# A change to a kernel

A Trainium2 kernel in Tile. Each change is traced through the code before it is run; then its result is given, and at the end why.

## The inputs

From the reference program:

~~~python
kernel_name = 'mk_cond_resid_d2_seqx_r4_6b83bc'
~~~

The reference program's inputs, by name, type and shape:

~~~text
x: float32 [16, 256, 256]
cond_8: float32 [16, 8]
L0_cond_W_up: float32 [8, 512, 256]
L0_cond_b_up: float32 [8, 512]
L0_cond_W_gate: float32 [8, 512, 256]
L0_cond_b_gate: float32 [8, 512]
L0_cond_W_down: float32 [8, 256, 512]
L0_cond_b_down: float32 [8, 256]
L1_cond_skill_gate: float32 [8, 256, 1024]
L1_cond_skill_up: float32 [8, 256, 1024]
L1_cond_skill_down: float32 [8, 1024, 256]
L1_cond_shared_gate: float32 [256, 1024]
L1_cond_shared_up: float32 [256, 1024]
L1_cond_shared_down: float32 [1024, 256]
~~~

## The kernel

This version passes the check below.

~~~python
from contextlib import ExitStack
import concourse.bass as bass
import concourse.tile as tile
from concourse import mybir
from concourse._compat import with_exitstack
F32 = mybir.dt.float32
I32 = mybir.dt.int32
AF = mybir.ActivationFunctionType
ALU = mybir.AluOpType
AX = mybir.AxisListType
FLT_MAX = 3.4028234663852886e38
B, S, D, E = 16, 256, 256, 8
H0, H1 = 512, 1024
P = 128
KD = D // P
K0 = H0 // P
KP = H1 // P // 2
NPR = B // 2
NA = 2 * B
NP2 = (NA - E) // 2
N2 = 2 * S
W0 = KD * H0
OG = W0 + 2 * K0 + KD
F0 = OG + W0
SCALE = 1.0 / 12
SPINS = 6
STEPS = (
    ("X", "A11", "B11"),
    ("Y", "A12", "B21"),
    ("X", "S2", "T2"),
    ("Q", "S1", "nT1"),
    ("X", "nS3", "nT3"),
    ("Y", "A22", "nT4"),
    ("Q", "nS4", "B22"),
)
OPENS = (True, True, False, True, False, True, False)
A_AT = {"A11": 0, "A12": 1, "A21": 2, "A22": 3}
S_AT = {"S1": 0, "S2": 1, "nS3": 2, "nS4": 3}
C11, C21, C12, C22 = range(4)
B_AT = {"B11": 0, "B21": 1, "T2": 2, "B22": 3, "nT1": 4, "nT3": 5, "nT4": 6}
UP, SINGLE_UP = 2, 8
@with_exitstack
def kernel_body(
    ctx: ExitStack,
    tc: tile.TileContext,
    x: bass.AP,
    cond: bass.AP,
    w0: bass.AP,
    w0d: bass.AP,
    wq: bass.AP,
    wd: bass.AP,
    out: bass.AP,
):
    nc = tc.nc
    SP, POOL = mybir.EngineType.SP, mybir.EngineType.Pool
    ctx.enter_context(tc.manual_schedule())
    const = ctx.enter_context(tc.tile_pool(name="const", bufs=1))
    wp = ctx.enter_context(tc.tile_pool(name="wp", bufs=2))
    work = ctx.enter_context(tc.tile_pool(name="work", bufs=2))
    dram = ctx.enter_context(tc.tile_pool(name="dram", bufs=1, space=bass.MemoryType.DRAM))
    ps = ctx.enter_context(tc.tile_pool(name="ps", bufs=2, space=bass.MemoryType.PSUM))
    x1d = dram.tile([B, P, KD, S], F32, name="x1d")
    def bank(tag, name):
        return ps.tile([P, N2], F32, tag=tag, name=name, bufs=1 if tag in "AB" else 2)
    def square(name):
        return work.tile([P, NA, NA], F32, tag="bt", name=name, bufs=7)
    lg = const.tile([P, B, E], F32, name="lg")
    nc.sync.dma_start(lg.rearrange("p b e -> p (b e)"), cond.partition_broadcast(P))
    def x_load(pr):
        t = work.tile([P, KD, N2], F32, tag="x0", name=f"x_{pr}", bufs=3)
        nc.sync.dma_start(t, x[pr])
        return t
    xs = {0: x_load(0)}
    idle = work.tile([P, N2], F32, tag="cp", name="idle", bufs=6)
    nc.vector.memset(idle, 1.0)
    spin = bank("Y", "spin")
    for _ in range(SPINS):
        nc.tensor.matmul(spin, lhsT=idle[:, :P], rhs=idle, start=True, stop=True)
    em8 = const.tile([P, E], F32, name="em8")
    for e in range(E):
        nc.vector.memset(em8[:, e : e + 1], float(e - E))
    em8b = em8.unsqueeze(1).to_broadcast([P, B, E])
    num = const.tile([P, NA], F32, name="num")
    for i in range(NA):
        nc.gpsimd.memset(num[:, i : i + 1], float(i))
    def over_experts(t):
        return t.unsqueeze(2).to_broadcast([P, B, E])
    ats = const.tile([P, NA], F32, name="ats")
    idx1 = const.tile([P, B], I32, name="idx1")
    def as_index(dst, src, shift, most):
        nc.vector.tensor_scalar(dst, src, float(shift), float(most), ALU.add, ALU.min)
    def first_largest(t, k):
        m = const.tile([P, B], F32, name=f"m_{k}")
        nc.vector.tensor_reduce(m, t, AX.X, ALU.max)
        cand = const.tile([P, B, E], F32, name=f"cand_{k}")
        nc.vector.tensor_tensor(cand, t, over_experts(m), ALU.is_equal)
        nc.vector.tensor_tensor(cand, cand, em8b, ALU.mult)
        at = ats[:, bass.ts(k, B)]
        nc.vector.tensor_reduce(at, cand, AX.X, ALU.min)
        return m, at
    m1, at1 = first_largest(lg, 0)
    as_index(idx1, at1, E, E - 1)
    exs_i = const.tile([P, NA], I32, name="exs_i")
    bs_i = const.tile([P, NA], I32, name="bs_i")
    wsort = const.tile([P, NA], F32, name="wsort")
    nwsort = const.tile([P, NA], F32, name="nwsort")
    def choices():
        hot = [const.tile([P, B, E], F32, name=f"hot_{k}") for k in range(2)]
        nc.vector.tensor_tensor(hot[0], em8b, over_experts(at1), ALU.is_equal)
        lg2 = const.tile([P, B, E], F32, name="lg2")
        nc.vector.tensor_scalar(lg2, hot[0], -2.0, 1.0, ALU.mult, ALU.add)
        nc.vector.scalar_tensor_tensor(lg2, lg2, FLT_MAX, lg, ALU.mult, ALU.min)
        _, at2 = first_largest(lg2, 1)
        nc.vector.tensor_tensor(hot[1], em8b, over_experts(at2), ALU.is_equal)
        nc.vector.tensor_scalar(ats, ats, float(-E), -1.0, ALU.max, ALU.min)
        rw = const.tile([P, B, E], F32, name="rw")
        nc.vector.tensor_tensor(rw, lg, over_experts(m1), ALU.subtract)
        nc.scalar.activation(rw, rw, AF.Exp)
        tot = const.tile([P, B], F32, name="tot")
        nc.vector.tensor_reduce(tot, rw, AX.X, ALU.add)
        nc.vector.reciprocal(tot, tot)
        nc.vector.tensor_tensor(rw, rw, over_experts(tot), ALU.mult)
        wts = const.tile([P, 2, B], F32, name="wts")
        for k in range(2):
            nc.vector.tensor_tensor(hot[k], rw, hot[k], ALU.mult)
            nc.vector.tensor_reduce(wts[:, k, :], hot[k], AX.X, ALU.add)
        den = const.tile([P, B], F32, name="den")
        nc.vector.tensor_tensor(den, wts[:, 0, :], wts[:, 1, :], ALU.add)
        nc.vector.reciprocal(den, den)
        wsc = const.tile([P, 2, B], F32, name="wsc")
        for k in range(2):
            nc.vector.tensor_tensor(wts[:, k, :], wts[:, k, :], den, ALU.mult)
        nc.vector.tensor_scalar(wsc, wts, SCALE, None, ALU.mult)
        nc.vector.scalar_tensor_tensor(wts, wts, 1.0 - SCALE, wsc, ALU.mult, ALU.add)
        return wts.rearrange("p k b -> p (k b)")
    def rows_of(t):
        return t.unsqueeze(2).to_broadcast([P, NA, NA])
    def cols_of(t):
        return t.unsqueeze(1).to_broadcast([P, NA, NA])
    def small(name):
        return const.tile([P, NA], F32, name=name)
    def order_of_work(wts):
        tt, red = nc.vector.tensor_tensor, nc.vector.tensor_reduce
        ab = square("ab")
        rank, count, base, left, pos, t = map(small, ("rank", "count", "base", "left", "pos", "t"))
        paired = small("paired")
        tt(ab, rows_of(ats), cols_of(ats), ALU.is_equal)
        yield
        red(count, ab, AX.X, ALU.add)
        yield
        low = square("low")
        tt(low, rows_of(num), cols_of(num), ALU.is_gt)
        yield
        tt(ab, ab, low, ALU.mult)
        yield
        red(rank, ab, AX.X, ALU.add)
        yield
        ci = const.tile([P, NA], I32, name="ci")
        nc.vector.tensor_copy(ci, count)
        nc.vector.tensor_single_scalar(ci, ci, -2, ALU.bitwise_and)
        nc.vector.tensor_copy(count, ci)
        tt(paired, rank, count, ALU.is_lt)
        yield
        tt(ab, rows_of(ats), cols_of(ats), ALU.is_gt)
        yield
        tt(ab, ab, cols_of(paired), ALU.mult)
        yield
        red(base, ab, AX.X, ALU.add)
        yield
        tt(base, base, rank, ALU.add)
        nc.vector.tensor_scalar(left, paired, -1.0, 1.0, ALU.mult, ALU.add)
        tt(low, low, cols_of(left), ALU.mult)
        yield
        red(t, low, AX.X, ALU.add)
        yield
        n_paired = const.tile([P, 1], F32, name="n_paired")
        red(n_paired, paired, AX.X, ALU.add)
        yield
        nc.vector.tensor_scalar(t, t, n_paired, None, ALU.add)
        tt(base, base, t, ALU.subtract)
        tt(base, base, paired, ALU.mult)
        yield
        tt(pos, base, t, ALU.add)
        at = square("at")
        tt(at, rows_of(num), cols_of(pos), ALU.is_equal)
        yield
        def sorted_(dst, v):
            got = square("got")
            tt(got, at, v, ALU.mult)
            red(dst, got, AX.X, ALU.add)
        sorted_(t, cols_of(ats))
        yield
        as_index(exs_i, t, E, E - 1)
        nb = num[:, :B].unsqueeze(1).unsqueeze(1).to_broadcast([P, NA, 2, B])
        got = square("got")
        tt(got.rearrange("p s (k b) -> p s k b", k=2), at.rearrange("p s (k b) -> p s k b", k=2), nb, ALU.mult)
        yield
        red(t, got, AX.X, ALU.add)
        yield
        as_index(bs_i, t, 0, B - 1)
        sorted_(wsort, cols_of(wts))
        yield
        nc.vector.tensor_scalar(nwsort, wsort, -1.0, None, ALU.mult)
    def held(t, i, most, engine=SP):
        return nc.values_load(
            t[0:1, i : i + 1],
            engines=[engine],
            min_val=0,
            max_val=most,
            skip_runtime_bounds_check_because="held between 0 and the largest index when it is made",
        )
    def l0_load(b):
        e = held(idx1, b, E - 1)
        w = work.tile([P, F0], F32, tag="c", name=f"w0_{b}")
        src = w0[bass.ds(e, 1)].rearrange("e p f -> (e p) f")
        for lo, hi in ((0, OG), (OG, F0)):
            nc.sync.dma_start(w[:, lo:hi], src[:, lo:hi])
        wdn = wp.tile([P, W0], F32, tag="d", name=f"w0d_{b}")
        nc.sync.dma_start(wdn, w0d[bass.ds(e, 1)].rearrange("e p f -> (e p) f"))
        return w, wdn
    def l0_up(b, w):
        pr, cols = b // 2, bass.ts(b % 2, S)
        wup = w[:, 0:W0].rearrange("p (c h) -> p c h", c=KD)
        wgt = w[:, OG:F0].rearrange("p (c h) -> p c h", c=KD)
        bu = w[:, W0 : W0 + K0]
        bg = w[:, W0 + K0 : W0 + 2 * K0]
        hid = work.tile([P, K0, S], F32, tag="bt", name=f"hid_{b}", bufs=7)
        for hh in range(K0 // 2):
            pu = bank("X", f"pu_{b}_{hh}").rearrange("p (j s) -> p j s", j=2)
            pg = bank("Q", f"pg_{b}_{hh}").rearrange("p (j s) -> p j s", j=2)
            for dst, wt in ((pu, wup), (pg, wgt)):
                for j in range(2):
                    for c in range(KD):
                        nc.tensor.matmul(
                            dst[:, j, :],
                            lhsT=wt[:, c, bass.ts(2 * hh + j, P)],
                            rhs=xs[pr][:, c, cols],
                            start=(c == 0),
                            stop=(c == KD - 1),
                        )
            for _ in range(2):
                next(order, None)
            sil = work.tile([P, 2, S], F32, tag="cp", name=f"sil_{b}_{hh}", bufs=6)
            for j in range(2):
                h = 2 * hh + j
                nc.scalar.activation(
                    sil[:, j, :], pu[:, j, :], AF.Silu, bias=bu[:, h : h + 1]
                )
                nc.vector.scalar_tensor_tensor(
                    hid[:, h, :], pg[:, j, :], bg[:, h : h + 1], sil[:, j, :],
                    ALU.add, ALU.mult,
                )
        return hid
    def l0_down(b, w, wdn, hid):
        pr, cols = b // 2, bass.ts(b % 2, S)
        wdn = wdn.rearrange("p (c d) -> p c d", c=K0)
        bd = w[:, W0 + 2 * K0 : OG]
        for c in range(KD):
            po = bank("AB"[c], f"po0_{b}_{c}")
            for h in range(K0):
                nc.tensor.matmul(
                    po[:, :S],
                    lhsT=wdn[:, h, bass.ts(c, P)],
                    rhs=hid[:, h, :],
                    start=(h == 0),
                    stop=(h == K0 - 1),
                )
            xv = xs[pr][:, c, cols]
            nc.vector.scalar_tensor_tensor(
                xv, po[:, :S], bd[:, c : c + 1], xv, ALU.add, ALU.add
            )
        nc.gpsimd.dma_start(x1d[b], xs[pr][:, :, cols])
        nc.gpsimd.dma_start(out[b], xs[pr][:, :, cols])
    class Unit:
        def __init__(self, n, experts=None, batches=None, at=None):
            self.n, self.at = n, at
            self.fixed_expert, self.fixed_batches = experts, batches
            self.width = 1 if at is not None and at >= 2 * NP2 else 2
            self.q, self.s = {}, {}
        def expert(self):
            if self.fixed_expert is not None:
                return self.fixed_expert
            if not hasattr(self, "e"):
                self.e = held(exs_i, self.at, E - 1)
            return self.e
        def batch(self, t, engine=SP):
            if self.fixed_batches is not None:
                return self.fixed_batches[t]
            return held(bs_i, self.at + t, B - 1, engine)
        def weight(self, t, sign=1):
            if self.at is None:
                return None
            v = wsort if sign > 0 else nwsort
            return v[:, self.at + t : self.at + t + 1]
        def load_q(self, j):
            t = wp.tile([P, 2, 4, P], F32, tag="q", name=f"q_{self.n}_{j}", bufs=6)
            src = wq[bass.ds(self.expert(), 1), j].rearrange("e p f -> (e p) f")
            nc.sync.dma_start(t.rearrange("p m k h -> p (m k h)"), src)
            self.q[j] = t
        def load_d(self):
            t = wp.tile([P, 4, KP, P], F32, tag="d", name=f"d_{self.n}")
            src = wd[bass.ds(self.expert(), 1)].rearrange("e p f -> (e p) f")
            nc.sync.dma_start(t.rearrange("p k j h -> p (k j h)"), src)
            self.d = t
        def load_x(self):
            t = work.tile([P, 7, S], F32, tag="xt", name=f"xt_{self.n}")
            for i in range(self.width):
                src = x1d[bass.ds(self.batch(i), 1)].rearrange("b p c s -> (b p) c s")
                nc.sync.dma_start(t[:, 2 * i : 2 * i + 2, :], src)
            self.xt = t
        def sums_x(self):
            if self.width == 2:
                self.sums_b(self.xt)
                self.x = {n: self.xt[:, i, :] for n, i in B_AT.items()}
        @staticmethod
        def sums_b(t):
            tt = nc.vector.tensor_tensor
            tt(t[:, 4:6, :], t[:, 0:3:2, :], t[:, 2:4, :], ALU.subtract)
            tt(t[:, 2, :], t[:, C22, :], t[:, 4, :], ALU.add)
            tt(t[:, 6, :], t[:, C21, :], t[:, 2, :], ALU.subtract)
        @staticmethod
        def sums_a(a, s):
            tt = nc.gpsimd.tensor_tensor
            tt(s("S1"), a("A21"), a("A22"), ALU.add)
            tt(s("S2"), s("S1"), a("A11"), ALU.subtract)
            tt(s("nS3"), a("A21"), a("A11"), ALU.subtract)
            tt(s("nS4"), s("S2"), a("A12"), ALU.subtract)
        def sums_q(self, j):
            if self.width == 2:
                s = wp.tile([P, 2, 4, P], F32, tag="s", name=f"s_{self.n}_{j}", bufs=5)
                q = self.q[j]
                self.sums_a(lambda n: q[:, :, A_AT[n], :], lambda n: s[:, :, S_AT[n], :])
                self.s[j] = s
        def sums_d(self):
            if self.width == 2:
                s = wp.tile([P, 4, KP, P], F32, tag="ds", name=f"ds_{self.n}")
                d = self.d
                self.sums_a(lambda n: d[:, A_AT[n]], lambda n: s[:, S_AT[n]])
                self.ds = s
        def add_out(self, ys):
            first = None
            for t in range(self.width):
                dst = out[bass.ds(self.batch(t, POOL), 1)].rearrange("b p c s -> (b p) c s")
                ins = nc.gpsimd.dma_start(dst, ys[:, :, t, :], accum_op=ALU.add)
                first = first or ins
    class Pair(Unit):
        def start(self):
            self.banks, self.copies, self.c, self.acts = {}, {}, {}, []
        def copy(self, j, n):
            t = work.tile([P, N2], F32, tag="cp", name=f"{n}_{self.n}_{j}", bufs=6)
            nc.scalar.activation(t, self.banks["X", j], AF.Copy)
            self.copies[n, j] = t
        def combine(self, j, block, n, tag, op):
            nc.vector.tensor_tensor(
                self.c[j][:, block].rearrange("p m s -> p (m s)"),
                self.copies[n, j], self.banks[tag, j], op,
            )
        def up(self, j, k):
            tag, a, b = STEPS[k]
            if k == 0:
                self.c[j] = work.tile([P, 4, 2, S], F32, tag="c", name=f"c_{self.n}_{j}")
            if OPENS[k]:
                self.banks[tag, j] = bank(tag, f"{tag}_{self.n}_{j}_{k}")
            for m in range(2):
                nc.tensor.matmul(
                    self.banks[tag, j][:, bass.ts(m, S)],
                    lhsT=self.q[j][:, m, A_AT[a], :] if a in A_AT else self.s[j][:, m, S_AT[a], :],
                    rhs=self.x[b],
                    start=OPENS[k] and m == 0,
                    stop=True,
                    skip_group_check=True,
                )
            if k == 0:
                self.copy(j, "u1")
            elif k == 1:
                self.combine(j, C11, "u1", "Y", ALU.add)
            elif k == 2:
                self.copy(j, "u2")
            elif k == 4:
                self.copy(j, "u3")
                self.combine(j, C22, "u3", "Q", ALU.subtract)
            elif k == 5:
                self.combine(j, C21, "u3", "Y", ALU.add)
            elif k == 6:
                self.combine(j, C12, "u2", "Q", ALU.subtract)
        def act(self, j):
            c = self.c[j]
            nc.scalar.activation(c[:, :, 0, :], c[:, :, 0, :], AF.Gelu_apprx_tanh)
            t = work.tile([P, 7, S], F32, tag="bt", name=f"bt_{self.n}_{j}", bufs=7)
            nc.vector.tensor_tensor(t[:, 0:4, :], c[:, :, 0, :], c[:, :, 1, :], ALU.mult)
            self.acts.append(t)
        def act_sums(self, j):
            self.sums_b(self.acts[j])
        def down(self, k):
            tag, a, b = STEPS[k]
            if k == 0:
                self.ys = work.tile([P, KD, 2, S], F32, tag="ys", name=f"ys_{self.n}")
            if OPENS[k]:
                self.banks[tag] = bank({"X": "A", "Q": "B", "Y": "Y"}[tag], f"d{tag}_{self.n}_{k}")
            src = self.d[:, A_AT[a]] if a in A_AT else self.ds[:, S_AT[a]]
            d = self.banks[tag][:, :S]
            for j in range(KP):
                nc.tensor.matmul(
                    d,
                    lhsT=src[:, j, :],
                    rhs=self.acts[j][:, B_AT[b], :],
                    start=OPENS[k] and j == 0,
                    stop=j == KP - 1,
                    skip_group_check=True,
                )
            def early(block):
                t = work.tile([P, S], F32, tag="dz", name=f"dz_{self.n}_{block}", bufs=4)
                w = self.weight(block // 2)
                nc.scalar.activation(t, self.banks["X"][:, :S], AF.Copy, scale=1.0 if w is None else w)
                self.copies[block] = t
            def late(block, tag, sign):
                t, src = self.copies[block], self.banks[tag][:, :S]
                dst = self.ys[:, block % 2, block // 2, :]
                w = self.weight(block // 2, sign)
                if w is None:
                    nc.vector.tensor_tensor(dst, t, src, ALU.add if sign > 0 else ALU.subtract)
                else:
                    nc.vector.scalar_tensor_tensor(dst, src, w, t, ALU.mult, ALU.add)
            if k == 0:
                early(C11)
            elif k == 1:
                late(C11, "Y", 1)
            elif k == 2:
                early(C12)
            elif k == 4:
                early(C22)
                early(C21)
                late(C22, "Q", -1)
            elif k == 5:
                late(C21, "Y", 1)
            elif k == 6:
                late(C12, "Q", -1)
                self.add_out(self.ys)
        def run(self, line):
            self.start()
            for j in range(KP):
                line.quarter()
                line.main(UP, lambda j=j: self.up(j, 0))
                line.main(UP, lambda j=j: self.up(j, 1))
                for k in (2, 3, 4, 5):
                    line.main(UP, lambda j=j, k=k: self.up(j, k))
                line.later(2 * UP, lambda j=j: self.up(j, 6))
                line.later(3 * UP, lambda j=j: self.act(j))
                line.later(6 * UP, lambda j=j: self.act_sums(j))
            for k in range(7):
                line.later(18 + 6 * k, lambda k=k: self.down(k))
            line.later(18 + 6 * 7, lambda: None)
    class Single(Unit):
        def up(self, j):
            pg, pu = bank("X", f"pg_{self.n}_{j}"), bank("Q", f"pu_{self.n}_{j}")
            for m, dst in enumerate((pg, pu)):
                for half in range(2):
                    for c in range(KD):
                        nc.tensor.matmul(
                            dst[:, bass.ts(half, S)],
                            lhsT=self.q[j][:, m, 2 * half + c, :],
                            rhs=self.xt[:, c, :],
                            start=(c == 0),
                            stop=(c == KD - 1),
                        )
            gel = work.tile([P, N2], F32, tag="cp", name=f"gel_{self.n}_{j}", bufs=6)
            act = work.tile([P, N2], F32, tag="cp", name=f"act_{self.n}_{j}", bufs=6)
            nc.scalar.activation(gel, pg, AF.Gelu_apprx_tanh)
            nc.vector.tensor_tensor(act, gel, pu, ALU.mult)
            self.acts.append(act)
        def down(self, j):
            if j == 0:
                self.po = bank("Y", f"po_{self.n}")
            for half in range(2):
                for c in range(KD):
                    nc.tensor.matmul(
                        self.po[:, bass.ts(c, S)],
                        lhsT=self.d[:, 2 * c + half, j, :],
                        rhs=self.acts[j][:, bass.ts(half, S)],
                        start=(j == 0 and half == 0 and c == 0),
                        stop=(j == KP - 1 and half == 1),
                        skip_group_check=True,
                    )
            if j == KP - 1:
                ys = work.tile([P, KD, 1, S], F32, tag="ys", name=f"ys_{self.n}")
                nc.scalar.activation(
                    ys.rearrange("p c t s -> p (c t s)"), self.po, AF.Copy, scale=self.weight(0)
                )
                self.add_out(ys)
        def run(self, line):
            self.acts = []
            for j in range(KP):
                line.quarter()
                line.main(SINGLE_UP, lambda j=j: self.up(j))
                line.later(SINGLE_UP, lambda j=j: self.down(j))
            line.later(SINGLE_UP, lambda: None)
    units = [Pair(0, E, (0, 1))]
    units += [Pair(1 + i, at=2 * i) for i in range(NP2)]
    units += [Single(1 + NP2 + i, at=2 * NP2 + i) for i in range(NA - 2 * NP2)]
    units += [Pair(len(units) + i, E, (2 * i, 2 * i + 1)) for i in range(1, NPR)]
    quarters = [(u, j) for u in units for j in range(KP)]
    Q_AHEAD, S_AHEAD = 5, 3
    class Line:
        def __init__(self):
            self.clock, self.waiting, self.at = 0, [], -1
        def main(self, time, f):
            f()
            self.clock += time
            self.flush(self.clock)
        def later(self, after, f):
            self.waiting.append((self.clock + after, len(self.waiting), f))
        def flush(self, until):
            while True:
                due = [w for w in self.waiting if w[0] <= until]
                if not due:
                    return
                first = min(due, key=lambda w: w[0])
                self.waiting.remove(first)
                first[2]()
        def quarter(self):
            self.at += 1
            n, j = divmod(self.at, KP)
            if self.at + Q_AHEAD < len(quarters):
                u, i = quarters[self.at + Q_AHEAD]
                u.load_q(i)
            if self.at + S_AHEAD < len(quarters):
                u, i = quarters[self.at + S_AHEAD]
                u.sums_q(i)
            if n + 1 < len(units):
                if j == 1:
                    units[n + 1].load_x()
                if j == 3:
                    units[n + 1].sums_x()
            if j == 0 and n:
                units[n].load_d()
            if j == 2:
                units[n].sums_d()
    pending, order = None, iter(())
    for b in range(B):
        w, wdn = l0_load(b)
        if b % 2 == 0 and b // 2 + 1 < NPR:
            xs[b // 2 + 1] = x_load(b // 2 + 1)
        hid = l0_up(b, w)
        if pending is not None:
            l0_down(*pending)
        pending = (b, w, wdn, hid)
        if b == 0:
            order = order_of_work(choices())
        if 8 <= b < 8 + Q_AHEAD:
            units[0].load_q(b - 8) if b < 12 else units[1].load_q(b - 12)
        if 10 <= b < 10 + S_AHEAD:
            units[0].sums_q(b - 10)
        if b == 13:
            units[0].load_x()
            units[0].sums_x()
    l0_down(*pending)
    units[0].load_d()
    line = Line()
    for u in units:
        u.run(line)
    line.flush(1 << 30)
def kernel(**inputs):
    import numpy as np
    import concourse.bacc as bacc
    from concourse.bass_utils import run_bass_kernel_spmd
    a = {k: np.asarray(v) for k, v in inputs.items()}
    def rows(w):
        *lead, r, f = w.shape
        w = w.reshape(*lead, r // P, P, f)
        w = np.swapaxes(w, -3, -2)
        return np.ascontiguousarray(w).reshape(*lead, P, (r // P) * f)
    def bias(v):
        return rows(v[..., None])
    def with_shared(w, s):
        return np.concatenate([a[w], a[s][None]], axis=0)
    w0 = np.concatenate(
        [
            rows(np.swapaxes(a["L0_cond_W_up"], 1, 2)),
            bias(a["L0_cond_b_up"]),
            bias(a["L0_cond_b_gate"]),
            bias(a["L0_cond_b_down"]),
            rows(np.swapaxes(a["L0_cond_W_gate"], 1, 2)),
        ],
        axis=-1,
    )
    wq = np.stack(
        [
            with_shared("L1_cond_skill_gate", "L1_cond_shared_gate"),
            with_shared("L1_cond_skill_up", "L1_cond_shared_up"),
        ]
    ).reshape(2, E + 1, KD, P, 2, KP, P)
    wq = wq.transpose(1, 5, 3, 0, 4, 2, 6).reshape(E + 1, KP, P, 2 * 4 * P)
    wd = with_shared("L1_cond_skill_down", "L1_cond_shared_down").reshape(E + 1, 2, KP, P, KD, P)
    wd = wd.transpose(0, 3, 4, 1, 2, 5).reshape(E + 1, P, 4 * KP * P)
    x = a["x"].reshape(NPR, N2, KD, P).transpose(0, 3, 2, 1)
    arrays = {
        "x_dram": x,
        "cond_dram": a["cond_8"].reshape(1, B * E),
        "w0_dram": w0,
        "w0d_dram": rows(np.swapaxes(a["L0_cond_W_down"], 1, 2)),
        "wq_dram": wq,
        "wd_dram": wd,
    }
    arrays = {k: np.ascontiguousarray(v) for k, v in arrays.items()}
    nc = bacc.Bacc("TRN2", target_bir_lowering=False, num_devices=1)
    args = [
        nc.dram_tensor(k, v.shape, mybir.dt.from_np(v.dtype), kind="ExternalInput").ap()
        for k, v in arrays.items()
    ]
    args.append(nc.dram_tensor("out_dram", (B, P, KD, S), F32, kind="ExternalOutput").ap())
    with tile.TileContext(nc) as tc:
        kernel_body(tc, *args)
    r = run_bass_kernel_spmd(nc, [arrays], core_ids=[0])
    y = r.results[0]["out_dram"]
    return np.ascontiguousarray(y.transpose(0, 3, 2, 1)).reshape(B, S, D)
~~~

## The check

Each version is built for the chip and then run in the instruction-level simulator with its race detector on. The run must end, and the outputs must be finite and agree with the reference within bounds. A version can fail by a data race, a semaphore race, a deadlock, NaN or inf, wrong values, a read of memory that it has not written, or a refusal by the build. The simulator fills memory that was never written with NaN and refuses most reads of bytes that still belong to an earlier tile. Tile gives a tile its slot at its first write; tiles of one tag take their slots in the order in which the code first writes them, while other ready work may be reordered; a deadlock over slots is found when the kernel is built.

## Change 1, to the kernel above

~~~diff
--- before.py
+++ after.py
@@ -211,19 +211,21 @@
         )
     def l0_load(b):
         e = held(idx1, b, E - 1)
-        w = work.tile([P, F0], F32, tag="c", name=f"w0_{b}")
         src = w0[bass.ds(e, 1)].rearrange("e p f -> (e p) f")
-        for lo, hi in ((0, OG), (OG, F0)):
-            nc.sync.dma_start(w[:, lo:hi], src[:, lo:hi])
-        wdn = wp.tile([P, W0], F32, tag="d", name=f"w0d_{b}")
+        w = wp.tile([P, OG], F32, tag="q", name=f"w0u_{b}", bufs=6), wp.tile(
+            [P, W0], F32, tag="s", name=f"w0g_{b}", bufs=5
+        )
+        nc.sync.dma_start(w[0], src[:, :OG])
+        nc.sync.dma_start(w[1], src[:, OG:])
+        wdn = wp.tile([P, W0], F32, tag="ds" if b % 2 else "d", name=f"w0d_{b}")
         nc.sync.dma_start(wdn, w0d[bass.ds(e, 1)].rearrange("e p f -> (e p) f"))
         return w, wdn
     def l0_up(b, w):
         pr, cols = b // 2, bass.ts(b % 2, S)
-        wup = w[:, 0:W0].rearrange("p (c h) -> p c h", c=KD)
-        wgt = w[:, OG:F0].rearrange("p (c h) -> p c h", c=KD)
-        bu = w[:, W0 : W0 + K0]
-        bg = w[:, W0 + K0 : W0 + 2 * K0]
+        wup = w[0][:, :W0].rearrange("p (c h) -> p c h", c=KD)
+        wgt = w[1].rearrange("p (c h) -> p c h", c=KD)
+        bu = w[0][:, W0 : W0 + K0]
+        bg = w[0][:, W0 + K0 : W0 + 2 * K0]
         hid = work.tile([P, K0, S], F32, tag="bt", name=f"hid_{b}", bufs=7)
         for hh in range(K0 // 2):
             pu = bank("X", f"pu_{b}_{hh}").rearrange("p (j s) -> p j s", j=2)
@@ -254,7 +256,7 @@
     def l0_down(b, w, wdn, hid):
         pr, cols = b // 2, bass.ts(b % 2, S)
         wdn = wdn.rearrange("p (c d) -> p c d", c=K0)
-        bd = w[:, W0 + 2 * K0 : OG]
+        bd = w[0][:, W0 + 2 * K0 :]
         for c in range(KD):
             po = bank("AB"[c], f"po0_{b}_{c}")
             for h in range(K0):
@@ -535,6 +537,15 @@
                 units[n].load_d()
             if j == 2:
                 units[n].sums_d()
+    loaded, summed = [], []
+    def load_ahead():
+        u, j = quarters[len(loaded)]
+        u.load_q(j)
+        loaded.append(j)
+    def sum_ahead():
+        u, j = quarters[len(summed)]
+        u.sums_q(j)
+        summed.append(j)
     pending, order = None, iter(())
     for b in range(B):
         w, wdn = l0_load(b)
@@ -546,14 +557,18 @@
         pending = (b, w, wdn, hid)
         if b == 0:
             order = order_of_work(choices())
-        if 8 <= b < 8 + Q_AHEAD:
-            units[0].load_q(b - 8) if b < 12 else units[1].load_q(b - 12)
-        if 10 <= b < 10 + S_AHEAD:
-            units[0].sums_q(b - 10)
-        if b == 13:
+        if b >= B - Q_AHEAD + 2:
+            load_ahead()
+        if b == B - 1:
             units[0].load_x()
             units[0].sums_x()
+        if b >= B - S_AHEAD + 1:
+            sum_ahead()
     l0_down(*pending)
+    while len(loaded) < Q_AHEAD:
+        load_ahead()
+    while len(summed) < S_AHEAD:
+        sum_ahead()
     units[0].load_d()
     line = Line()
     for u in units:
~~~

### Trace

1. The diff, hunk by hunk.
- `l0_load`: the tile `w` (tag "c", `[P, F0]`) becomes `w[0]` (pool `wp`, tag "q", `[P, OG]`, 6 slots) and `w[1]` (tag "s", `[P, W0]`, 5 slots). `wdn` alternates between tags "d" and "ds", 2 slots each.
- `l0_up`: `wup`, `bu`, `bg` come from `w[0]`, `wgt` from `w[1]`.
- `l0_down`: `bd` comes from `w[0]`.
- New helpers `load_ahead` and `sum_ahead` walk `quarters`.
- Main loop: q loads at b = 13, 14, 15, sums at b = 14, 15, `load_x`/`sums_x` at b = 15, the rest after the last `l0_down`.

2. Shapes. KD = 2, K0 = 4, KP = 4, W0 = 1024, OG = 1024 + 8 + 2 = 1034, F0 = 2058. `src[:, :OG]` is 1034 wide and fills `w[0]`; `src[:, OG:]` is 1024 wide and fills `w[1]`. `bu` = 1024:1028, `bg` = 1028:1032, `bd` = 1032:1034, two columns for c = 0, 1. The host order is up, b_up, b_gate, b_down, gate, which matches. Every byte read is written by the two DMAs in `l0_load`. All operands are fp32 in SBUF, loaded by plain copies from SP.

3. Space, per partition. Tag "q" grows from 4096 B to 4136 B (4160 if padded to 32 B, 4224 to 128 B): 384 to 768 B more over 6 slots. Tag "c" shrinks from 8232 B to 8192 B (`[P, 4, 2, S]`): at least 80 B less over 2 slots. "s" stays 4096 B; `wdn` at 4096 B fits in "d" and "ds", which are 4·4·128·4 = 8192 B.
Sum before the change: `wp` q 24576 + d 16384 + s 20480 + ds 16384 = 77824. `work`: bt 7·7168 = 50176, x0 3·4096 = 12288, cp 6·2048 = 12288, c 2·8256 = 16512, xt 14336, ys 2·4096 = 8192, dz 4096, total 117888. `const`: seven `[P, B, E]` tiles 3584 B plus about 26 small tiles of at most 128 B, about 3000 B. That gives about 202300 B. The Trainium skill, "SBUF — State Buffer", puts usable space at about 208 KiB, 212992 B. About 10 KiB is free, more than the growth.

4. Tag "q", order of first writes: u0 … u13, q0, u14, q1, u15, q2, q3, q4, then the line's q5 onward. The condition `b >= B - Q_AHEAD + 2` is b ≥ 13, so three loads fall in the loop and two in the `while`. Tile u_b is last read as `bd` in `l0_down(b)`, traced in trip b+1.
With 6 slots, u6 needs u0 (released in trip 1). q0 is the 15th and needs u8; u14 needs u9, q1 u10, u15 u11, q2 u12, q3 u13 (trip 14). q4 needs q0 by strict rotation, or any free slot from a free pool.
Can q4 block? Live at that point are q0..q3; u14 and u15 have been read by `l0_down(14)` and `l0_down(15)`, both traced earlier. From a free pool, two slots are free: q4 takes one and q5, loaded in the first `line.quarter()`, the other. Six tiles q0..q5 are then live, equal to the 6 slots. q6 in the second `quarter()` needs q0.

5. When is q0 released? `up(0, 6)` has `a = "nS4"` and reads `s`, not `q`. The last matmul on q0 is `up(0, 5)` with "A22", a `line.main` item of quarter 0, traced before the second `quarter()`. The count closes at six, with the scheduler allocating from a free pool. A strict rotation would pair q4 with q0 and stall SP ahead of `units[0].load_d()`; that load feeds only `sums_d` at j == 2 and `down`, while q0's readers need only `xt`, `s0`, loaded earlier. q0 would still be released, then q5 would wait on u14's slot, already free. No cycle either way.

6. Tag "s", 5 slots: g0 … g14, s0 (trip 14), g15, s1 (trip 15), s2 (after). `b >= B - S_AHEAD + 1` is b ≥ 14. g_b is last read by the matmuls of `l0_up(b)`. At g15 the live tiles are s0 and at most g14; at s2 they are s0, s1. First `quarter()` writes s3, second s4, third s5, which needs s0. s0's last reader is `up(0, 6)`, queued at clock 12 + 4 = 16, flushed inside quarter 1, before the third `quarter()`. Under strict rotation s3 would sit five after s0 minus nothing: order s0, g15, s1, s2, s3, s4, so s4 would need s0. s4 is written by Pool in the second `quarter()`, while `up(0, 6)` waits behind `up(1, 0)` and `up(1, 1)` on PE, which need q1 ("A11", "A12") and not s4. No cycle there either.

7. Does each sum follow its load? `sums_q(j)` reads `self.q[j]`. s0 at b = 14 reads q0 (loaded b = 13); s1 at b = 15 reads q1 (b = 14); s2 reads q2 (b = 15). `quarters[0..3]` are unit 0, `quarters[4]` is unit 1, j = 0. The line continues at index 0 + 5 for loads and 0 + 3 for sums, so nothing is skipped or repeated.

8. `quarters[4]` calls `expert()`, which reads `exs_i` through `held`. Is `exs_i` written first? The generator advances 4 times per `l0_up` from b = 1. Counting yields gives 18, then the `nwsort` line on the 19th call, reached in trip 5. `exs_i` is written long before the load, now after trip 15.

9. Tags "d" and "ds". Even b uses "d", odd b "ds"; `wdn` of b is last read in `l0_down(b)` in trip b+1, and tile b+4 reuses its slot. `units[0].load_d()` follows d12 and d14, both read by then. The first `sums_d` tile follows ds13 and ds15, released by `l0_down(15)`. The second, for unit 1, finds the other slot. Slot pressure falls compared with one tag.

10. `units[0].load_x()` reads `x1d[0]` and `x1d[1]`, written by `nc.gpsimd.dma_start(x1d[b], ...)` in trips 1 and 2. `x1d` is a DRAM pool tile, so Tile tracks the dependency. It now stands after `l0_down(14)` and before the write of `x1d[15]`; any write-after-read wait runs forward in trace order. `sums_x` on DVE waits for the SP load, which sits behind q2's load, and q2 has a free slot. `self.x` is set before `up(0, 0)`.

11. Tag "c" now holds only the `c_` tiles, first written by `combine`, which loses its wait on layer-0 weights and gains no new one. Tag "bt", the PSUM banks and the `out` writes are untouched.

12. Weighing. Slices match the host layout, space fits with about 10 KiB spare, and every new slot wait points at readers traced earlier or independent of the waiter. The riskiest new access is the load of q4 and q5 into tag "q" after u14 and u15; it is closed by `l0_down(*pending)` standing before `while len(loaded) < Q_AHEAD`. The remaining risks are a slot deadlock at build and a space refusal, neither shown by the counts. The version is expected to pass.

Verdict before the run: it passes the check (chance of passing: 85 in 100).

### Result

The version passed the check. It also gave the right result on a Trainium2 chip.

## Why change 1 passed

A near version deadlocked:

~~~text
DeadlockException: Deadlock detected!
Tile w0u_13_953 (needed by I-955, InstDMACopy from kernel.py::218) is waiting for a slot of tag 'q' of pool 'wp' (bufs=6); all of that tag's slots are held by q_0_0_702, q_0_1_758, q_0_2_816, q_0_3_877, q_1_0_940, w0u_12_887.
If the tiles on a line above must be live at the same time, raise bufs= for their tag or give some of them another tag.
  line 613, in kernel: with tile.TileContext(nc) as tc:
~~~

From that version to this one:

~~~diff
--- before.py
+++ after.py
@@ -538,4 +538,13 @@
             if j == 2:
                 units[n].sums_d()
+    loaded, summed = [], []
+    def load_ahead():
+        u, j = quarters[len(loaded)]
+        u.load_q(j)
+        loaded.append(j)
+    def sum_ahead():
+        u, j = quarters[len(summed)]
+        u.sums_q(j)
+        summed.append(j)
     pending, order = None, iter(())
     for b in range(B):
@@ -549,12 +558,16 @@
         if b == 0:
             order = order_of_work(choices())
-        if 8 <= b < 8 + Q_AHEAD:
-            units[0].load_q(b - 8) if b < 12 else units[1].load_q(b - 12)
-        if 10 <= b < 10 + S_AHEAD:
-            units[0].sums_q(b - 10)
-        if b == 13:
+        if b >= B - Q_AHEAD + 2:
+            load_ahead()
+        if b == B - 1:
             units[0].load_x()
             units[0].sums_x()
+        if b >= B - S_AHEAD + 1:
+            sum_ahead()
     l0_down(*pending)
+    while len(loaded) < Q_AHEAD:
+        load_ahead()
+    while len(summed) < S_AHEAD:
+        sum_ahead()
     units[0].load_d()
     line = Line()
~~~

Moving `w[0]` into tag "q" makes the layer-0 weights share 6 slots with the prefetched `q_` tiles. A `q_` tile stays live until the line runs, which is after the whole layer-0 loop. The deciding rule comes from the message and the code: tiles of one tag that are live together must not exceed `bufs=6`.

In the near version `if 8 <= b < 8 + Q_AHEAD` loads five `q_` tiles in trips 8 to 12. The message lists them, `q_0_0_702` to `q_1_0_940`, plus `w0u_12_887`, and `w0u_13_953` waits for a slot. `w0u_12` is freed only by the `bd` read in `l0_down(12)`. That call is written after `l0_up(13)`, which needs `w0u_13`, and this order likely closes the cycle. Seven tiles are needed against six slots. Tile found this while building, so no program was produced.

Here `if b >= B - Q_AHEAD + 2` starts the loads at trip 13. At the write of `w0u_15` the live tiles are `w0u_14`, `w0u_15`, q0 and q1. `while len(loaded) < Q_AHEAD` loads q3 and q4 after `l0_down(*pending)`. In the original kernel `w` had tag "c", so the early loads had tag "q" to themselves.

The trace in hindsight. Steps 4 and 5 decided it: they counted tag "q" with the loads at b ≥ 13 and q3, q4 after `l0_down(15)`.

Step 6 is false at "s3 would sit five after s0": in the order s0, g15, s1, s2, s3, s4, tile s3 is four after s0 and s4 is five after it, as the rest of that sentence has it.



Step 5 left free pool against rotation open, and step 10 assumed Tile tracks `x1d`. The pass shows that neither made this version fail.

To carry over. When a change moves short-lived tiles into a tag that also holds prefetched tiles, count the tiles of that tag live at each first write against `bufs`. Under `tc.manual_schedule()`, check that the last reader of at least one slot is not written, on its own engine, after the waiting write or after work that needs the waiting tile.
